# Handshake for the one-hot buffers of the scatter-add stage: four per-buffer semaphores that are counted up by their makers and down by the tensor engine

A Trainium2 kernel in raw Bass, reviewed for correctness before it was run.

## The reference

~~~python
import numpy as np
import jax
import jax.numpy as jnp
def _softmax(x, axis=-1):
    return jax.nn.softmax(x, axis=axis)
def _gelu(x):
    return jax.nn.gelu(x, approximate=True)
def _silu(x):
    return jax.nn.silu(x)
def _sigmoid(x):
    return jax.nn.sigmoid(x)
def _layernorm(x, axis=-1, eps=1e-05):
    m = jnp.mean(x, axis=axis, keepdims=True)
    v = jnp.var(x, axis=axis, keepdims=True)
    return (x - m) / jnp.sqrt(v + eps)
def _scatter_add(tgt, idx, src, axis=0):
    return tgt.at[idx].add(src)
def _segment_sum(src, seg, n):
    return jax.ops.segment_sum(src, seg, n)
kernel_name = 'mk_gnn_resnorm_d1_gnn_r8_c74cbb'
def setup_inputs(seed: int=0):
    np.random.seed(seed)
    _w = jnp.asarray
    def _rec_inputs():
        import jax
        import jax.numpy as jnp
        _gk = jax.random.key(seed)
        x = -0.0003713 + 1 * jax.random.normal(jax.random.fold_in(_gk, 1), (6250, 256), jnp.float32)
        src = jax.random.randint(jax.random.fold_in(_gk, 2), (100000,), 0, 6250, jnp.int32)
        dst = jnp.minimum((6250 * jax.random.uniform(jax.random.fold_in(_gk, 3), (100000,)) ** 2.0).astype(jnp.int32), 49999)
        _o = jnp.argsort(dst, stable=True)
        src = src[_o]
        dst = dst[_o]
        edge_attr_64 = 0.000189758 + 1.00013 * jax.random.normal(jax.random.fold_in(_gk, 12), (100000, 64), jnp.float32)
        return (x, src, dst, edge_attr_64)
    x, src, dst, edge_attr_64 = _rec_inputs()
    def _L0_gnn_setup():
        import jax, jax.numpy as jnp
        import numpy as np
        N_NODES = 6250
        N_EDGES = 100000
        NODE_IN = 256
        EDGE_OUT = 64
        GLOBAL_IN = 128
        NODE_OUT = 256
        HIDDEN = 512
        N_GRAPHS = 64
        key = jax.random.key(seed)
        ks = jax.random.split(key, 8)
        x = jax.random.normal(ks[0], (N_NODES, NODE_IN), dtype=jnp.float32)
        edge_index = jax.random.randint(ks[1], (2, N_EDGES), 0, N_NODES, dtype=jnp.int64)
        edge_attr = jax.random.normal(ks[2], (N_EDGES, EDGE_OUT), dtype=jnp.float32)
        u = jax.random.normal(ks[3], (N_GRAPHS, GLOBAL_IN), dtype=jnp.float32)
        batch = jnp.sort(jax.random.randint(ks[4], (N_NODES,), 0, N_GRAPHS, dtype=jnp.int64))
        in_dim = NODE_IN + EDGE_OUT + GLOBAL_IN
        b1s = 1.0 / np.sqrt(in_dim)
        b2s = 1.0 / np.sqrt(HIDDEN)
        W1 = jax.random.uniform(ks[5], (in_dim, HIDDEN), dtype=jnp.float32, minval=-b1s, maxval=b1s)
        b1 = jnp.zeros((HIDDEN,), dtype=jnp.float32)
        W2 = jax.random.uniform(ks[6], (HIDDEN, NODE_OUT), dtype=jnp.float32, minval=-b2s, maxval=b2s)
        b2 = jnp.zeros((NODE_OUT,), dtype=jnp.float32)
        return {'x': x, 'edge_index': edge_index, 'edge_attr': edge_attr, 'u': u, 'batch': batch, 'W1': W1, 'b1': b1, 'W2': W2, 'b2': b2}
    _L0_gnn_all = _L0_gnn_setup()
    _L0_gnn_in = {k: v for k, v in _L0_gnn_all.items() if k in ('u', 'W1', 'b1', 'W2', 'b2')}
    del _L0_gnn_all
    return {'x': x, 'src': src, 'dst': dst, 'edge_attr_64': edge_attr_64, 'L0_gnn_u': _L0_gnn_in['u'], 'L0_gnn_W1': _L0_gnn_in['W1'], 'L0_gnn_b1': _L0_gnn_in['b1'], 'L0_gnn_W2': _L0_gnn_in['W2'], 'L0_gnn_b2': _L0_gnn_in['b2']}
def reference(x, src, dst, edge_attr_64, L0_gnn_u, L0_gnn_W1, L0_gnn_b1, L0_gnn_W2, L0_gnn_b2):
    import jax
    import jax.numpy as jnp
    def _L0_gnn_ref(x, edge_index, edge_attr, u, batch, W1, b1, W2, b2):
        import jax, jax.numpy as jnp
        import numpy as np
        N_NODES = 6250
        N_EDGES = 100000
        NODE_IN = 256
        EDGE_OUT = 64
        GLOBAL_IN = 128
        NODE_OUT = 256
        HIDDEN = 512
        N_GRAPHS = 64
        n = x.shape[0]
        src = edge_index[0]
        sums = jax.ops.segment_sum(edge_attr, src, num_segments=n)
        counts = jax.ops.segment_sum(jnp.ones((edge_attr.shape[0],), edge_attr.dtype), src, num_segments=n)
        edge_attr_agg = sums / jnp.maximum(counts, 1.0)[:, None]
        u_expanded = u[batch]
        combined = jnp.concatenate([x, edge_attr_agg, u_expanded], axis=1)
        h = jax.nn.relu(combined @ W1 + b1)
        return h @ W2 + b2
    edge_index = jnp.stack([src, dst])
    batch0 = jnp.zeros((6250,), jnp.int32)
    x = _layernorm(x + _L0_gnn_ref(x, edge_index, edge_attr_64, L0_gnn_u, batch0, L0_gnn_W1, L0_gnn_b1, L0_gnn_W2, L0_gnn_b2), axis=-1)
    return x
_drawn_inputs = setup_inputs
def setup_inputs(seed=0):
    import zlib
    import numpy as np
    out = dict(_drawn_inputs(seed))
    spreads = {'L0_gnn_b1': (0.0, 0.1), 'L0_gnn_b2': (0.0, 0.1)}
    factors = {}
    for name, (base, spread) in spreads.items():
        noise = np.random.default_rng([zlib.crc32(name.encode()), seed]).standard_normal(out[name].shape)
        drawn = base * np.exp(spread * noise) if base else spread * noise
        out[name] = jnp.asarray(drawn.astype(out[name].dtype))
    for name, factor in factors.items():
        out[name] = (out[name] * factor).astype(out[name].dtype)
    return out
~~~

## The kernel before

This version passed the check below.

Parts that the change does not touch are left out, as marked.

~~~python
from contextlib import ExitStack
import concourse.bass as bass
from concourse import mybir
F32 = mybir.dt.float32
F32R = mybir.dt.float32r
BF16 = mybir.dt.bfloat16
I16 = mybir.dt.int16
I32 = mybir.dt.int32
U32 = mybir.dt.uint32
U16 = mybir.dt.uint16
U8 = mybir.dt.uint8
ALU = mybir.AluOpType
ACT = mybir.ActivationFunctionType
AX = mybir.AxisListType
P = 128
NODES, DIM = 6250, 256
EDGES, FEAT = 100000, 64
HID = 512
EPS = 1e-5
NP = 125
COLS = NODES // NP
BUCKETS = COLS // 2
ROW = FEAT + 1
XPART = 112
KX = DIM // P
KH = HID // P
FULL = EDGES // P
PART_ROWS = EDGES - FULL * P
BT = 3
CB = 6
CT = BT * CB
PITCH = [FEAT + 2 * h for h in range(3)]
PLANE_AT = CT * PITCH[1]
EDGE_COLS = 2 * PLANE_AT + CT * PITCH[2]
CHUNKS = -(-(FULL + 1) // CT)
TILES = CHUNKS * CT
BATCHES = CHUNKS * CB
HALF_S = CB // 2
HALF_C = CHUNKS // 2
GROUP = 4
SLOTS = GROUP
assert (BT * P + BUCKETS * (GROUP - 1)) // GROUP <= P
MOST_GROUPS = (BT * P + BUCKETS * (GROUP - 1)) // GROUP
PLANE = FEAT + 2
PART = 3 * PLANE
NODE = PLANE + FEAT
GROW = SLOTS * PART
LAST_EDGES = [sum(P if t < FULL - (CHUNKS - 1) * CT else PART_ROWS if t == FULL - (CHUNKS - 1) * CT else 0
                  for t in range(s, CT, CB)) for s in range(CB)]
MOST_ROWS = (CHUNKS - 1) * CB * MOST_GROUPS + sum((n + BUCKETS * (GROUP - 1)) // GROUP for n in LAST_EDGES)
SUPERS = (MOST_ROWS + BUCKETS * (P - 1)) // P
SUPER_PAIRS = -(-SUPERS // 2)
ZERO_SUPER = 2 * SUPER_PAIRS
TRASH = (ZERO_SUPER + 2) * P
TRASH_SLOTS = CB
ZTRASH = TRASH + TRASH_SLOTS * P
CLEARS = BUCKETS + 1
SORT_ROWS = ZTRASH + CLEARS * P
SPARE = P - MOST_GROUPS
SUPER_COLS = -(-SUPERS // P)
PLACES = SLOTS * P
OWN = 1024
assert MOST_GROUPS * GROUP < OWN
E1 = BUCKETS + 1
SOON = 24
MAGIC = 12582912.0
CLEAR_BATCHES = BATCHES - SOON
CLEAR_LAST = CLEARS * P - (SPARE - 1) * CLEAR_BATCHES
assert 0 < CLEAR_LAST <= CLEAR_BATCHES
FAR = 1.0e6
FAR_ROW = 65000.0
BIN = BUCKETS * CT
TILE_BIN = BUCKETS * CB
BANK_COLS = 512 // ROW
PAIR_BANKS = -(-BUCKETS // BANK_COLS)
BANKS = 2 * PAIR_BANKS
PSUM_BUFS = 3
PAIR_BUFS = 8
HOT_BUFS = 4
BODY = 2 * PAIR_BUFS
SUP_TURNS = SUPER_PAIRS // PAIR_BUFS
PLACES_AT_ONCE = 4
assert 2 * SUPER_PAIRS - SUP_TURNS * BODY <= PLACES_AT_ONCE
ACT_SLOT = SLOTS - 1
ACT_OF = 4
ACT_TURN = BODY // ACT_OF * (ACT_OF - 1)
def act_slots(k):
    return k // ACT_OF * (ACT_OF - 1) + min(k % ACT_OF, ACT_OF - 1)
TURN = 3
TURNS = CHUNKS // TURN
assert CHUNKS == TURNS * TURN + 2
X_FIRST = 3
WHERE_CHUNK = 30
X_LAST = COLS - CHUNKS - X_FIRST
LOOK = 11
LOOKS = -(-(BATCHES - SOON) // LOOK)
assert LOOKS + 3 <= CHUNKS
X_COLS = 10
X_PIECES = COLS // X_COLS
X_PIECE = X_COLS * DIM
B2_AHEAD = 3
Z_BUFS = 3
assert X_PIECES * X_COLS == COLS and X_COLS % 2 == 0 and X_COLS // 2 >= B2_AHEAD
STEPS = COLS // 2
PAIR = 10
PAIRS = STEPS // PAIR
NW = 2 * NP
def build(nc, x, src, attr, u, w1, b1, w2, b2, out):
    sorted_rows = nc.dram_tensor("sorted_rows", [SORT_ROWS, GROW], BF16, kind="Internal").ap()
    first_d = nc.dram_tensor("first_d", [BATCHES, E1], U8, kind="Internal").ap()
    jump_d = nc.dram_tensor("jump_d", [BATCHES, E1], U16, kind="Internal").ap()
    clear_d = nc.dram_tensor("clear_d", [CLEARS * P], U32, kind="Internal").ap()
    where_d = nc.dram_tensor("where_d", [2, SUPER_COLS * P], I32, kind="Internal").ap()
# ... lines 114 to 119 left out
    with ctx:
        def sb(name, shape, dt=F32):
            return ctx.enter_context(nc.sbuf_tensor(name, shape, dt))
        def edge_sb(name, shape, dt=F32):
            return edge_ctx.enter_context(nc.sbuf_tensor(name, shape, dt))
        def pb(name, shape, dt=F32):
            return ctx.enter_context(nc.psum_tensor(name, shape, dt))
        def sem(name):
            return ctx.enter_context(nc.semaphore(name))
# ... lines 129 to 199 left out
        H_AT = (COLS * KH * NP * 4 - CHUNKS * BIN * 2) // 4
# ... lines 201 to 210 left out
        EARLY = X_FIRST * KH * NP
# ... lines 212 to 235 left out
        sup_pair = [h_ctx.enter_context(nc.sbuf_tensor(f"sup{k}", [P, 2, SLOTS, PART], BF16)) for k in range(PAIR_BUFS)]
        sup = [sup_pair[k // 2][:, k % 2, :, :] for k in range(BODY)]
        onehot = [h_ctx.enter_context(nc.sbuf_tensor(f"onehot{k}", [P, SLOTS, 2 * P], BF16)) for k in range(HOT_BUFS)]
        apart = [h_ctx.enter_context(nc.sbuf_tensor(f"apart{k}", [P, 2 * P], BF16)) for k in range(2)]
# ... lines 240 to 243 left out
        h_r = [[sb(f"h{b}_{part}", [P, KH * NW], F32R) for part in ("high", "low")] for b in range(2)]
        place_in = [sup[k][:, :, NODE:NODE + 2].bitcast(F32) for k in range(BODY)]
        ps = pb("ps", [P, 8 * 512])
        def bank(k, n=512, at=0):
# ... lines 248 to 264 left out
        s_clear = sem("s_clear")
        s_src = sem("s_src")
        s_node = sem("s_node")
        s_bucket = sem("s_bucket")
        s_count = sem("s_count")
        s_group = sem("s_group")
        s_prefix = sem("s_prefix")
        s_place = sem("s_place")
        s_place_out = sem("s_place_out")
        s_place_in = [sem(f"s_place_in{k}") for k in range(2)]
        s_first_x = sem("s_first_x")
        s_pick = sem("s_pick")
        s_idx = sem("s_idx")
        s_supers = sem("s_supers")
        s_lookup = sem("s_lookup")
        s_where = sem("s_where")
        s_where_out = sem("s_where_out")
        s_where_in = sem("s_where_in")
        s_zero_super = sem("s_zero_super")
        s_clear_out = sem("s_clear_out")
        s_clear_in = sem("s_clear_in")
        s_w = sem("s_w")
        s_b1 = sem("s_b1")
        s_b2 = sem("s_b2")
        s_bias_p = sem("s_bias_p")
        s_bias = sem("s_bias")
        s_attr = [sem(f"s_attr{a}") for a in range(TURN)]
        s_rest = sem("s_rest")
        s_low = sem("s_low")
        s_aux = sem("s_aux")
        s_rank_p = sem("s_rank_p")
        s_pos = sem("s_pos")
        s_perm = sem("s_perm")
        s_sorted = sem("s_sorted")
        s_pay = sem("s_pay")
        s_sent = [sem(f"s_sent{s}") for s in range(CB)]
        s_x = [sem(f"s_x{a}") for a in range(TURN)]
        s_xt_p = sem("s_xt_p")
        s_xt = sem("s_xt")
        s_pre_p = sem("s_pre_p")
        s_pre = sem("s_pre")
        s_sup = [sem(f"s_sup{k}") for k in range(PAIR_BUFS)]
        s_hot_d = sem("s_hot_d")
        s_hot_a = sem("s_hot_a")
        s_apart = sem("s_apart")
        s_added = sem("s_added")
        s_table = sem("s_table")
        s_xs = [sem(f"s_xs{k}") for k in range(X_PIECES)]
        s_xb = sem("s_xb")
        s_own_act = sem("s_own_act")
        s_own_dve = sem("s_own_dve")
        s_w2 = sem("s_w2")
        s_rc = sem("s_rc")
        s_agg = sem("s_agg")
        s_aggt_p = sem("s_aggt_p")
        s_aggt = sem("s_aggt")
        s_mean_hi = sem("s_mean_hi")
        s_mean_lo = sem("s_mean_lo")
        s_h_p = sem("s_h_p")
        s_hsum = sem("s_hsum")
        s_h = sem("s_h")
        s_relu = sem("s_relu")
        s_h_lo = sem("s_h_lo")
        s_w_hi = sem("s_w_hi")
        s_w_lo = sem("s_w_lo")
        s_y = sem("s_y")
        s_z = sem("s_z")
        s_stats = sem("s_stats")
        s_mv = sem("s_mv")
        s_std = sem("s_std")
        s_rstd = sem("s_rstd")
        s_shift = sem("s_shift")
        s_out = sem("s_out")
        s_store = [sem(f"s_store{b}") for b in range(Z_BUFS)]
        PSUM_FREE = PSUM_BUFS
        PERM_FREE = CB
        CONSTS = 18 + SLOTS
        SUP_FREE = BODY
        block = ctx.enter_context(nc.Block())
        @block.sync
        def _(sp):
            sp.wait_ge(s_fill, 1)
            with nc.allow_non_contiguous_dma(reason="one edge per partition"):
                sp.dma_start(src_i[:, 0:FULL], src_main).then_inc(s_src, 16)
                sp.dma_start(src_i[0:PART_ROWS, FULL:FULL + 1],
                             src[FULL * P:EDGES].rearrange("(p o) -> p o", o=1)).then_inc(s_src, 16)
# ... lines 351 to 429 left out
            def find_rows(m, count=PAIR_BUFS):
                sp.load(row_regs[0:count], where_row[0:1, bass.ds(m * PAIR_BUFS + SUPER_COLS * P, count)])
            def super_turn(m, count=PAIR_BUFS, found=False):
                if not found:
                    find_rows(m, count)
                for k in range(count):
                    at = sp.snap(row_regs[k], min_val=0, max_val=ZERO_SUPER * P)
                    sp.wait_ge(s_added, m * BODY + (2 * k + 2))
                    sp.dma_start(sup_pair[k][:, :, :, :].rearrange("p s r w -> p s (r w)"),
                                 sorted_rows[bass.ds(at, 2 * P), :].rearrange("(s p) w -> p s w", p=P)
# ... lines 440 to 442 left out
            for s in range(CB):
                sp.wait_ge(s_sent[s], 16 * CHUNKS)
            super_turn(0, found=True)
            with sp.Fori(1, SUP_TURNS) as m:
                super_turn(m)
# ... lines 448 to 547 left out
        def _(act):
            act.sem_inc(s_pay, PSUM_FREE)
            def node_column(a, c):
                nc.scalar.copy(plane(a, 1)[:, :, FEAT + 1:FEAT + 2], node_at[:, bass.ds(c * CT, CT)].unsqueeze(2)
                               ).then_inc(s_aux, 1)
            def evacuate(c, s, first=False):
                if not first:
                    act.wait_ge(s_sent[s], c * 16)
                act.wait_ge(s_sorted, c * CB + (s + 1 + PERM_FREE))
# ... lines 557 to 561 left out
            def save_pre(d, b=0):
                act.wait_ge(s_pre_p, d + 2)
                act.sem_inc(s_own_act, 1)
                for k in range(KH):
                    last = nc.scalar.activation(pre[:, bass.ds(d * (KH * NP) + k * NP, NP)], pre_p[b][:, k * NP:(k + 1) * NP],
                                                ACT.Identity, bias=hid_bias[:, k:k + 1])
                last.then_inc(s_pre, 1)
            def chunk(c, a, first=False, ahead=True):
                for s in range(CB):
                    if s == CB - 2:
# ... lines 572 to 577 left out
                        node_column((a + 1) % TURN, c + 1)
            act.sem_inc(s_pre_p, 1)
            act.wait_ge(s_const, 1)
            nc.scalar.activation(shift[:, 0, 0:1], ones[:, 0:1], ACT.Identity, bias=1.0)
            act.wait_ge(s_bias_p, 1)
            act.wait_ge(s_b1, 16)
            for k in range(KH):
                nc.scalar.activation(hid_bias[:, k:k + 1], bias_p[:, k:k + 1], ACT.Identity, bias=b1_col[:, k:k + 1]
                                     ).then_inc(s_bias, 1)
            act.wait_ge(s_bias, KH)
            save_xt(0)
            for d in range(1, X_FIRST):
                save_xt(d)
                save_pre(d - 1)
            save_pre(X_FIRST - 1)
            act.wait_ge(s_node, 10)
            act.wait_ge(s_clear, 2 + 4 * TURN)
            node_column(0, 0)
            for a in range(TURN):
                chunk(a, a, first=(a == 0))
            with act.Fori(1, TURNS) as m:
                for a in range(TURN):
                    chunk(m * TURN + a, a)
            chunk(CHUNKS - 2, 0)
            chunk(CHUNKS - 1, 1, ahead=False)
            for n in range(1, X_LAST):
                d = COLS - X_LAST + n
                save_xt(d, n % 2, others=1)
                save_pre(d - 1, (n - 1) % 2)
            save_pre(COLS - 1, (X_LAST - 1) % 2)
            def super_turn(m, count=BODY):
                for k in range(count):
                    if k % ACT_OF == ACT_OF - 1:
                        continue
                    n = act_slots(k)
                    if k % 2 == 0:
                        act.wait_ge(s_sup[k // 2], m * 16 + 16)
                    act.wait_ge(s_added, m * BODY + (k + 1 + SUP_FREE - HOT_BUFS))
                    nc.scalar.activation(apart[n % 2][:, :], node_of[:, :], ACT.Abs, scale=-1.0,
                                         bias=place_in[k][:, ACT_SLOT, :]).then_inc(s_apart, 1)
                    act.wait_ge(s_apart, m * ACT_TURN + (n + 1))
                    nc.scalar.activation(onehot[k % HOT_BUFS][:, ACT_SLOT, :], apart[n % 2][:, :], ACT.Relu, scale=-1.0,
                                         bias=1.0).then_inc(s_hot_a, 1)
            with act.Fori(0, SUP_TURNS) as m:
                super_turn(m)
            super_turn(SUP_TURNS, 2 * SUPER_PAIRS - SUP_TURNS * BODY)
            def save_aggt(g, b):
                act.wait_ge(s_aggt_p, g + (1 + PAIR))
                act.wait_ge(s_h_p, g + 1)
                nc.scalar.copy(aggt[b][:, :], aggt_p[b]).then_inc(s_aggt, 1)
            def relu(g, b):
                act.wait_ge(s_hsum, g * 2 + (2 + 4))
                act.wait_ge(s_y, g + 1)
                act.sem_inc(s_own_act, 1)
                nc.scalar.activation(h_r[b][0][:, :], pre[:, bass.ds(g * (KH * NW), KH * NW)], ACT.Relu).then_inc(s_h, 1)
                act.wait_ge(s_h, g + 1)
                act.sem_inc(s_own_act, 1)
                for c in range(2):
                    half = pre[:, bass.ds(g * (KH * NW) + c * (KH * NP), KH * NP)]
                    nc.scalar.activation(half, half, ACT.Relu).then_inc(s_relu, 1)
            def deviation(g, b):
                act.wait_ge(s_mv, g * 2 + 2)
                nc.scalar.activation(std[0:NP, b, :], mv[0:NP, b, :, 1], ACT.Sqrt,
                                     bias=eps_col[0:NP, :]).then_inc(s_std, 1)
            def normalize(g, b):
                act.wait_ge(s_shift, g + 1)
                whole = z[g % Z_BUFS]
                for c in range(2):
                    nc.scalar.activation(whole[0:NP, c * DIM:(c + 1) * DIM], whole[0:NP, c * DIM:(c + 1) * DIM],
                                         ACT.Identity, scale=rstd[0:NP, b, c:c + 1],
                                         bias=shift[0:NP, b, c:c + 1]).then_inc(s_out, 1)
            def step(g, b, left=STEPS):
                deviation(g, b)
                if left > 3:
                    save_aggt(g + 3, 1 - b)
                if left > 2:
                    relu(g + 2, b)
                normalize(g, b)
            save_aggt(0, 0)
            save_aggt(1, 1)
            relu(0, 0)
            save_aggt(2, 0)
            relu(1, 1)
            for g in range(STEPS):
                step(g, g % 2, STEPS - g)
        @block.tensor
        def _(pe):
            pe.sem_inc(s_sorted, PERM_FREE)
            pe.sem_inc(s_pre, 1)
            def transpose_x(d, x_rows, b=0):
                for k in range(KX):
                    last = nc.tensor.transpose(xt_p[b][:, k * NP:(k + 1) * NP], x_rows[:, k * P:(k + 1) * P],
                                               ident[0:NP, 0:NP])
                last.then_inc(s_xt_p, 1)
            def first_layer_x(d, b=0, others=0):
                pe.wait_ge(s_xt, d + 1)
                pe.wait_ge(s_pre, d + (1 - others))
                for k in range(KH):
                    for c in range(KX):
                        last = nc.tensor.matmul(pre_p[b][:, k * NP:(k + 1) * NP], w1x[:, c, k * P:(k + 1) * P],
                                                xt[b][:, c, :], start=(c == 0), stop=(c == KX - 1))
                last.then_inc(s_pre_p, 1)
            def keep_going(n):
                for k in range(n):
                    nc.tensor.matmul(bank(3), ones[:, :], ones[:, 0:1].to_broadcast([P, 512]), start=True, stop=True)
            pe.wait_ge(s_const, 1)
            keep_going(32)
# ... lines 685 to 687 left out
            for k in range(KH):
                last = nc.tensor.matmul(bias_p[:, k:k + 1], w1u[:, k * P:(k + 1) * P], u_col[:, :],
                                        start=True, stop=True)
            last.then_inc(s_bias_p, 1)
            def transpose_first(d):
                transpose_x(d, x_first[0:NP, d * DIM:(d + 1) * DIM])
# ... lines 694 to 703 left out
            for c in range(HALF_C, CHUNKS):
                last = count(c)
            last.then_inc(s_count, 1)
            first_layer_x(1)
            transpose_first(2)
# ... lines 709 to 711 left out
            nc.tensor.matmul(before_p[0:CHUNKS, :, :], tri_strict[0:CHUNKS, 0:CHUNKS], groups_b[0:CHUNKS, :, :],
                             start=True, stop=False)
            for k in range(CB - 1):
                last = nc.tensor.matmul(
                    before_p[0:CHUNKS, k + 1:CB, :], ones[0:CHUNKS, 0:CHUNKS],
                    groups_b[0:CHUNKS, k, :].unsqueeze(1).to_broadcast([CHUNKS, CB - 1 - k, BUCKETS]),
                    start=False, stop=(k == CB - 2))
            last.then_inc(s_prefix, 1)
            def rank(c):
                hots = in_bucket[:, bass.ds(c * BIN, BIN)]
                nc.tensor.matmul(rank_p, tri[:, :], hots, start=True, stop=False)
                for t in range(1, BT):
                    nc.tensor.matmul(rank_p[:, t * TILE_BIN:BIN], ones[:, :], hots[:, 0:(BT - t) * TILE_BIN],
                                     start=False, stop=False)
                begin = first_b[:, :, :].rearrange("c b s -> c (b s)").unsqueeze(1).to_broadcast([P, BT, TILE_BIN])
                nc.tensor.matmul(rank_p.rearrange("p (t n) -> p t n", t=BT),
                                 group_size[:, bass.ds(c, 1)].to_broadcast([P, P]), begin,
                                 start=False, stop=True).then_inc(s_rank_p, 1)
            def sort_batch(c, a, s):
                pe.wait_ge(s_perm, c * CB + (s + 1))
# ... lines 732 to 734 left out
                for r in range(SLOTS):
                    for t in range(BT):
                        places = perm[s][:, t, r * P:(r + 1) * P]
                        last = nc.tensor.matmul(slot_p[s % PSUM_BUFS][r].rearrange("p (h f) -> p h f", f=PLANE), places,
                                                parts(a, t * CB + s), start=(t == 0 and r % 2 == 0),
                                                stop=(t == BT - 1 and r % 2 == 1))
                last.then_inc(s_sorted, 1)
            def chunk(c, m, a, ranks=True, first=False):
                pe.wait_ge(s_aux, c + 1)
                for s in range(CB - 2):
                    sort_batch(c, a, s)
                pe.wait_ge(s_pos, c + 2 if ranks else CHUNKS)
                if first:
                    pe.wait_ge(s_x[a], m * 32 + 32)
                    transpose_x(c + X_FIRST, x_stage[a][0:NP, :])
                first_layer_x(c + X_FIRST)
                following = (a + 1) % TURN
                pe.wait_ge(s_x[following], m * 32 + (32 if following else 64))
                transpose_x(c + (1 + X_FIRST), x_stage[following][0:NP, :])
                sort_batch(c, a, CB - 2)
# ... lines 755 to 758 left out
            pe.wait_ge(s_clear, 2 + 4 * TURN)
            pe.wait_ge(s_xt, X_FIRST)
            pe.wait_ge(s_place, 1)
            rank(0)
            first_layer_x(2)
            pe.wait_ge(s_pos, 1)
            rank(1)
            for a in range(TURN):
                chunk(a, 0, a, first=(a == 0))
            with pe.Fori(1, TURNS) as m:
                for a in range(TURN):
                    chunk(m * TURN + a, m, a)
            chunk(CHUNKS - 2, TURNS, 0, ranks=False)
            chunk(CHUNKS - 1, TURNS, 1, ranks=False)
            pe.wait_ge(s_pay, BATCHES - 2 + PSUM_FREE)
            pe.sem_inc(s_added, SUP_FREE)
            def clear_table(k):
                nc.tensor.matmul(table_p[k], zeros[:, :], zeros[:, 0:1].to_broadcast([P, table_p[k].shape[1]]),
                                 start=True, stop=False)
            for n in range(1, X_LAST):
                d = COLS - X_LAST + n
                a = (d - X_FIRST) % TURN
                pe.wait_ge(s_x[a], (d - X_FIRST) // TURN * 32 + 32)
                transpose_x(d, x_stage[a][0:NP, :], n % 2)
                first_layer_x(d - 1, (n - 1) % 2, others=min(n - 1, 1))
            pe.wait_ge(s_pay, BATCHES + PSUM_FREE)
            for k in range(2, BANKS - 2):
                clear_table(k)
            first_layer_x(COLS - 1, (X_LAST - 1) % 2, others=1)
            clear_table(0)
            clear_table(BANKS - 2)
            pe.wait_ge(s_pre, COLS)
            clear_table(1 if X_LAST % 2 else BANKS - 1)
            pe.wait_ge(s_pre, COLS + 1)
            clear_table(BANKS - 1 if X_LAST % 2 else 1)
            pe.wait_ge(s_where_in, 16)
            table_regs = [pe.alloc_register(f"table_reg{k}") for k in range(BODY)]
            def find_tables(k, at):
                pe.load(table_regs[k:k + PLACES_AT_ONCE], where_row[0:1, bass.ds(at, PLACES_AT_ONCE)])
            def super_turn(m, count=BODY):
                for k in range(count):
                    at = pe.snap(table_regs[k], min_val=0, max_val=(PAIR_BANKS - 1) * 1024 + (BANK_COLS - 1) * ROW)
                    pe.wait_ge(s_hot_d, m * BODY + (k + 1))
                    if k % ACT_OF != ACT_OF - 1:
                        pe.wait_ge(s_hot_a, m * ACT_TURN + act_slots(k + 1))
                    for r in range(SLOTS):
                        for h in range(2):
                            for part, width in ((0, FEAT), (1, FEAT), (2, ROW)):
                                last = nc.tensor.matmul(ps[:, bass.ds(at + h * 512, width)],
                                                        onehot[k % HOT_BUFS][:, r, h * P:(h + 1) * P],
                                                        sup[k][:, r, part * PLANE:part * PLANE + width],
                                                        start=False, stop=False)
                        if r == 0 and k % PLACES_AT_ONCE == 2 and count == BODY:
                            following = k - 2 + PLACES_AT_ONCE
                            find_tables(following % BODY, m * BODY + following)
                    last.then_inc(s_added, 1)
            find_tables(0, 0)
            with pe.Fori(0, SUP_TURNS) as m:
                super_turn(m)
            super_turn(SUP_TURNS, 2 * SUPER_PAIRS - SUP_TURNS * BODY)
            for k in range(BANKS):
                last = nc.tensor.matmul(table_p[k], zeros[:, :], zeros[:, 0:1].to_broadcast([P, table_p[k].shape[1]]),
                                        start=False, stop=True)
            last.then_inc(s_table, 1)
            pe.wait_ge(s_w_lo, 2)
            pe.wait_ge(s_agg, 4)
            pe.sem_inc(s_aggt_p, PAIR)
            pe.sem_inc(s_h_p, 2)
            pe.sem_inc(s_y, 2)
            def transpose_means(g, b):
                if g >= 2:
                    pe.wait_ge(s_aggt, g - 1)
                pe.wait_ge(s_mean_lo, g // 2 + 1)
                for c in range(2):
                    both = mean_parts[g // 2 % 2][0:NP, g % 2 * 2 + c, :, :].rearrange("p s f -> p (s f)")
                    last = nc.tensor.transpose(aggt_p[b][:, c * NP:(c + 1) * NP], both.bitcast(F32), ident[0:NP, 0:NP])
                last.then_inc(s_aggt_p, 1)
            def first_layer_edges(g, b):
                pe.wait_ge(s_aggt, g + 1)
                if g == 1:
                    pe.wait_ge(s_agg, 6)
                pe.wait_ge(s_hsum, g * 2 + 2)
                for k in range(KH):
                    at = k // 2 * 512 + k % 2 * NW
                    nc.tensor.matmul(h_p[b][:, at:at + NW], w1er[0][:, k * P:(k + 1) * P], aggt[b][:, :],
                                     start=True, stop=False)
                    last = nc.tensor.matmul(h_p[b][:, at:at + NW], w1er[1][:, k * P:(k + 1) * P], aggt[b][:, :],
                                            start=False, stop=True)
                last.then_inc(s_h_p, 1)
            def second_layer(g, b):
                if g == 0:
                    pe.wait_ge(s_agg, BANKS)
                pe.wait_ge(s_h, g + 1)
                pe.wait_ge(s_z, g * 2 + 2)
                for c in range(2):
                    for part in range(2):
                        if part == 1:
                            pe.wait_ge(s_h_lo, g * 2 + (c + 1 + 4))
                        for k in range(KH):
                            at = (c * KH + k) * NP
                            for w_part in range(2 - part):
                                last = nc.tensor.matmul(y_p[b][0:NP, c * DIM:(c + 1) * DIM],
                                                        h_r[b][part][:, at:at + NP],
                                                        w2r[w_part][:, k * DIM:(k + 1) * DIM],
                                                        start=(part == k == w_part == 0), stop=(part == 1 and k == KH - 1))
                last.then_inc(s_y, 1)
            transpose_means(0, 0)
            transpose_means(1, 1)
# ... lines 867 to 874 left out
        def _(dve):
# ... lines 876 to 978 left out
            def find_rows(k, lo, hi):
# ... lines 980 to 987 left out
                dve.wait_ge(s_pick, 7 + 2 * k)
                rows = P if k == 0 else MOST_GROUPS
                nc.vector.scalar_tensor_tensor(idx[0:rows, lo:hi], picked[0:rows, lo:hi], lane[0:rows, 0:1],
                                               trash[0:rows, lo:hi], ALU.add, ALU.min).then_inc(s_idx, 1)
            place(0)
            def find_places(c, s):
                dve.wait_ge(s_pos, c + 1)
                dve.wait_ge(s_sorted, c * CB + (s + 1))
                for t in range(BT):
                    last = nc.vector.tensor_scalar(perm[s][:, t, :], place_of[:, :],
                                                   pos[:, bass.ds(c * CT + (t * CB + s), 1)], None, ALU.is_equal)
                last.then_inc(s_perm, 1)
            def chunk(c, a, loaded, look=None):
                ahead = (a + 1) % TURN
                find_places(c, 0)
                if loaded is not None:
                    rest(0, ahead, loaded)
                find_places(c, 1)
                if c == 0:
                    low_part(0, 1, 0)
                if loaded is not None:
                    low_part(c + 1, 0, ahead)
                find_places(c, 2)
                if loaded is not None:
                    rest(1, ahead, loaded)
                find_places(c, 3)
                if loaded is not None:
                    low_part(c + 1, 1, ahead)
                find_places(c, 4)
                find_places(c, 5)
                if loaded is not None:
                    place(c + 1)
                if c == 0:
                    constants()
                if look is not None:
                    find_rows(*look)
            chunk(0, 0, 16, (0, 0, SOON))
# ... lines 1025 to 1037 left out
            nc.vector.tensor_tensor(zidx[:, :], zrow[:, :], ztrash[:, :], ALU.min).then_inc(s_idx, 1)
            def look(c):
                return c, SOON + (c - 1) * LOOK, min(SOON + c * LOOK, BATCHES)
            def find_supers():
                nc.vector.tensor_tensor(passed[:, :, :],
                                        super_of[:, 1:E1].unsqueeze(1).to_broadcast([P, SUPER_COLS, BUCKETS]),
                                        super_f[:, :].unsqueeze(2).to_broadcast([P, SUPER_COLS, BUCKETS]), ALU.is_le
                                        ).then_inc(s_lookup, 1)
                nc.vector.tensor_scalar(beyond[:, :], super_f[:, :], 2.0, super_of[:, BUCKETS:E1], ALU.mult, ALU.is_ge
                                        ).then_inc(s_lookup, 1)
                dve.wait_ge(s_lookup, 6)
                nc.vector.tensor_reduce(bucket_at[:, :], passed[:, :, :], AX.X, ALU.add).then_inc(s_lookup, 1)
                nc.vector.scalar_tensor_tensor(beyond[:, :], beyond[:, :], FAR, super_f[:, :], ALU.mult, ALU.add
                                               ).then_inc(s_lookup, 1)
                dve.wait_ge(s_lookup, 8)
                nc.vector.tensor_scalar(where[:, 1, :], beyond[:, :], float(ZERO_SUPER // 2), float(2 * P), ALU.min,
                                        ALU.mult).then_inc(s_where, 1)
                nc.vector.tensor_scalar(column[:, :], bucket_at[:, :], float(BUCKETS - 1), None, ALU.min).then_inc(s_lookup, 1)
                dve.wait_ge(s_lookup, 9)
                nc.vector.tensor_scalar(bank_at[:, :], column[:, :], 1.0 / BANK_COLS, -0.5 + 0.5 / BANK_COLS, ALU.mult,
                                        ALU.add).then_inc(s_lookup, 1)
                dve.wait_ge(s_lookup, 10)
                nc.vector.tensor_scalar(bank_at[:, :], bank_at[:, :], MAGIC, MAGIC, ALU.add, ALU.subtract
                                        ).then_inc(s_lookup, 1)
                nc.vector.tensor_scalar(column[:, :], column[:, :], float(ROW), None, ALU.mult).then_inc(s_lookup, 1)
                dve.wait_ge(s_lookup, 12)
                nc.vector.scalar_tensor_tensor(where[:, 0, :], bank_at[:, :], float(1024 - BANK_COLS * ROW), column[:, :],
                                               ALU.mult, ALU.add).then_inc(s_where, 1)
            for c in range(1, CHUNKS - 2):
                if c == WHERE_CHUNK:
                    find_supers()
                chunk(c, c % TURN, ((c + 1) // TURN + 1) * 16, look(c) if c <= LOOKS else None)
            chunk(CHUNKS - 2, (CHUNKS - 2) % TURN, 16 * (TURNS + 2))
            chunk(CHUNKS - 1, (CHUNKS - 1) % TURN, None)
            def super_turn(m, count=BODY):
                for k in range(count):
                    if k % 2 == 0:
                        dve.wait_ge(s_sup[k // 2], m * 16 + 16)
                    dve.wait_ge(s_added, m * BODY + (k + 1 + SUP_FREE - HOT_BUFS))
                    for r in range(SLOTS if k % ACT_OF == ACT_OF - 1 else ACT_SLOT):
                        last = nc.vector.tensor_scalar(onehot[k % HOT_BUFS][:, r, :], node_of[:, :], place_in[k][:, r, :],
                                                       None, ALU.is_equal)
                    last.then_inc(s_hot_d, 1)
            with dve.Fori(0, SUP_TURNS) as m:
                super_turn(m)
            super_turn(SUP_TURNS, 2 * SUPER_PAIRS - SUP_TURNS * BODY)
            dve.sem_inc(s_hsum, 4)
            dve.sem_inc(s_z, 4)
            for b in range(Z_BUFS):
                dve.sem_inc(s_store[b], 32)
            dve.wait_ge(s_table, 1)
            def table_bank(k):
                lo = k // 2 * BANK_COLS
                hi = min(lo + BANK_COLS, BUCKETS)
                return lo, hi, table_p[k].rearrange("p (c r) -> p c r", r=ROW)
            counts = rcount[:, :].rearrange("p (b h) -> p h b", h=2)
            for k in range(BANKS):
                lo, hi, sums = table_bank(k)
                nc.vector.tensor_scalar(counts[:, k % 2, lo:hi].unsqueeze(2), sums[:, :, FEAT:ROW], 1.0, None, ALU.max
                                        ).then_inc(s_rc, 1)
            dve.wait_ge(s_rc, BANKS)
            nc.vector.reciprocal(rcount[:, :], rcount[:, :]).then_inc(s_rc, 1)
            dve.wait_ge(s_rc, BANKS + 1)
            dve.wait_ge(s_w_lo, 2)
            mean_of = means[:, :].rearrange("p (b h f) -> p h b f", h=2, f=FEAT)
            def mean(k):
                lo, hi, sums = table_bank(k)
                nc.vector.tensor_tensor(mean_of[:, k % 2, lo:hi, :], sums[:, :, 0:FEAT],
                                        counts[:, k % 2, lo:hi].unsqueeze(2).to_broadcast([P, hi - lo, FEAT]),
                                        ALU.mult).then_inc(s_agg, 1)
            def hidden_sum(g, b):
                dve.wait_ge(s_h_p, g + 3)
                both = pre[:, bass.ds(g * (2 * KH * NP), 2 * KH * NP)].rearrange("p (c k n) -> p k c n", c=2, n=NP)
                for r in range(2):
                    nc.vector.tensor_tensor(
                        both[:, 2 * r:2 * r + 2, :, :],
                        h_p[b][:, r * 512:r * 512 + 2 * NW].rearrange("p (k c n) -> p k c n", k=2, c=2),
                        both[:, 2 * r:2 * r + 2, :, :], ALU.add).then_inc(s_hsum, 1)
            def split_means(q):
                b, n = q % 2, min(4, COLS - q * 4)
                if q >= 2:
                    dve.wait_ge(s_aggt_p, 2 * q - 2 + PAIR)
                whole = means[0:NP, q * 4 * FEAT:(q * 4 + n) * FEAT].rearrange("p (c f) -> p c f", f=FEAT)
                high, low = mean_parts[b][0:NP, 0:n, 0, :], mean_parts[b][0:NP, 0:n, 1, :]
                nc.vector.tensor_copy(high, whole).then_inc(s_mean_hi, 1)
# ... lines 1123 to 1164 left out
_INS = ["x", "src", "edge_attr_64", "L0_gnn_u", "L0_gnn_W1", "L0_gnn_b1", "L0_gnn_W2", "L0_gnn_b2"]
def kernel(**inputs):
# ... lines 1167 to 1169 left out
    from concourse.bass_utils import run_bass_kernel_spmd as _run
    nc = _bacc.Bacc("TRN2", target_bir_lowering=False, num_devices=1)
    arrays, args = {}, []
    for name in _INS:
        a = _np.ascontiguousarray(inputs[name])
        arrays[f"in_{name}"] = a
        args.append(nc.dram_tensor(f"in_{name}", a.shape, _mybir.dt.from_np(a.dtype), kind="ExternalInput").ap())
    out = nc.dram_tensor("out_0", (NODES, DIM), F32, kind="ExternalOutput").ap()
# ... lines 1178 to 1181 left out
~~~

## The change

The scatter-add loop lets the vector and scalar engines build one-hot tiles in four rotating buffers, and the tensor engine multiplies them into the PSUM table. The change replaces two ever-growing counters by one semaphore per buffer, which rises by one for each maker of the tile. The tensor engine waits for the constant 1 or 2, and its first matmul on the tile takes the same amount off again. The tensor engine's waits inside the loop then need no value computed from the trip number.

~~~diff
--- before.py
+++ after.py
@@ -303,10 +303,9 @@
         s_xt = sem("s_xt")
         s_pre_p = sem("s_pre_p")
         s_pre = sem("s_pre")
         s_sup = [sem(f"s_sup{k}") for k in range(PAIR_BUFS)]
-        s_hot_d = sem("s_hot_d")
-        s_hot_a = sem("s_hot_a")
+        s_hot = [sem(f"s_hot{k}") for k in range(HOT_BUFS)]
         s_apart = sem("s_apart")
         s_added = sem("s_added")
         s_table = sem("s_table")
         s_xs = [sem(f"s_xs{k}") for k in range(X_PIECES)]
@@ -616,9 +615,9 @@
                     nc.scalar.activation(apart[n % 2][:, :], node_of[:, :], ACT.Abs, scale=-1.0,
                                          bias=place_in[k][:, ACT_SLOT, :]).then_inc(s_apart, 1)
                     act.wait_ge(s_apart, m * ACT_TURN + (n + 1))
                     nc.scalar.activation(onehot[k % HOT_BUFS][:, ACT_SLOT, :], apart[n % 2][:, :], ACT.Relu, scale=-1.0,
-                                         bias=1.0).then_inc(s_hot_a, 1)
+                                         bias=1.0).then_inc(s_hot[k % HOT_BUFS], 1)
             with act.Fori(0, SUP_TURNS) as m:
                 super_turn(m)
             super_turn(SUP_TURNS, 2 * SUPER_PAIRS - SUP_TURNS * BODY)
             def save_aggt(g, b):
@@ -797,18 +796,21 @@
                 pe.load(table_regs[k:k + PLACES_AT_ONCE], where_row[0:1, bass.ds(at, PLACES_AT_ONCE)])
             def super_turn(m, count=BODY):
                 for k in range(count):
                     at = pe.snap(table_regs[k], min_val=0, max_val=(PAIR_BANKS - 1) * 1024 + (BANK_COLS - 1) * ROW)
-                    pe.wait_ge(s_hot_d, m * BODY + (k + 1))
-                    if k % ACT_OF != ACT_OF - 1:
-                        pe.wait_ge(s_hot_a, m * ACT_TURN + act_slots(k + 1))
+                    makers = 1 if k % ACT_OF == ACT_OF - 1 else 2
+                    pe.wait_ge(s_hot[k % HOT_BUFS], makers)
+                    taken = False
                     for r in range(SLOTS):
                         for h in range(2):
                             for part, width in ((0, FEAT), (1, FEAT), (2, ROW)):
                                 last = nc.tensor.matmul(ps[:, bass.ds(at + h * 512, width)],
                                                         onehot[k % HOT_BUFS][:, r, h * P:(h + 1) * P],
                                                         sup[k][:, r, part * PLANE:part * PLANE + width],
                                                         start=False, stop=False)
+                                if not taken:
+                                    last.then_inc(s_hot[k % HOT_BUFS], -makers)
+                                    taken = True
                         if r == 0 and k % PLACES_AT_ONCE == 2 and count == BODY:
                             following = k - 2 + PLACES_AT_ONCE
                             find_tables(following % BODY, m * BODY + following)
                     last.then_inc(s_added, 1)
@@ -1076,9 +1078,9 @@
                     dve.wait_ge(s_added, m * BODY + (k + 1 + SUP_FREE - HOT_BUFS))
                     for r in range(SLOTS if k % ACT_OF == ACT_OF - 1 else ACT_SLOT):
                         last = nc.vector.tensor_scalar(onehot[k % HOT_BUFS][:, r, :], node_of[:, :], place_in[k][:, r, :],
                                                        None, ALU.is_equal)
-                    last.then_inc(s_hot_d, 1)
+                    last.then_inc(s_hot[k % HOT_BUFS], 1)
             with dve.Fori(0, SUP_TURNS) as m:
                 super_turn(m)
             super_turn(SUP_TURNS, 2 * SUPER_PAIRS - SUP_TURNS * BODY)
             dve.sem_inc(s_hsum, 4)
~~~

## The check

The check is the build for the chip, then a run in the instruction-level simulator with its race detector on. The run must end, and the outputs must be finite and agree with the reference within bounds. The ways it can end:

A. it passes
B. a data race: two accesses to the same memory (SBUF, PSUM or DRAM) that nothing orders, a PSUM bank conflict among them
C. a semaphore race: a wait that different increments can meet, or an increment or clear that is not ordered with a wait and can change what the wait sees
D. deadlock or hang: instructions wait on each other for ever, whether the build finds the cycle, the simulator stops, or the run times out
E. NaN or inf turns up in an output or on the way
F. wrong values: finite, but they differ from the reference by more than the check allows
G. a read of memory that was never written or still holds another tile's data, or an access out of bounds
H. the build refuses the kernel: no space, an operand or instruction that the hardware rules do not allow, or a check of the builder such as low-precision accumulation
I. the chip stops the program with an error

## The review, before the run

Sizes. `CHUNKS` = 44 and `MOST_ROWS` = 29752, so `SUPERS` = 257 and `SUPER_PAIRS` = 129. `SUP_TURNS` = 16, and 2 tiles remain after the loop. That makes 258 tiles.

Counts. `BODY` = 16 and `HOT_BUFS` = `ACT_OF` = 4, so buffer 3 always has one maker and buffers 0 to 2 always have two. The vector engine gives 258 increments. The scalar engine gives 16·12 + 2 = 194. The tensor engine takes off 64·1 + 194·2 = 452, which is the sum. The two tail tiles use buffers 0 and 1 with two makers each. No count is lost, so this does not hang by arithmetic.

Makers against the decrement. Both makers of tile k+4 wait for `s_added` at `m * BODY + (k + 1 + SUP_FREE - HOT_BUFS)`, which for that tile means that tile k's last matmul has completed. Matmuls complete in program order, so the decrement on tile k's first matmul has landed before either maker raises the semaphore again. One maker cannot supply both counts of a wait for 2. Safe.

Overwriting of `onehot` and `sup`. The makers and the DMA queue still wait on `s_added`, as before. The tensor engine learns of the `sup` load through its makers, which waited on `s_sup`. Safe if each wait is met by the right increments.

The tensor engine's own wait against its own decrement. This is the doubtful place. For one buffer the value runs 1, 2, 0, 1, 2. The wait for tile k+4 is `pe.wait_ge(s_hot[k % HOT_BUFS], makers)`, with the same constant as tile k's wait. It is right only if tile k's decrement has landed first. Otherwise it is met by tile k's two old increments.

The decrement sits on `last.then_inc(s_hot[k % HOT_BUFS], -makers)`, so it fires when that matmul completes. The wait comes later in the same stream, but program order is not completion. The PSUM page of the Trainium skill says the sequencer only waits for earlier instructions to be dispatched, not completed.

The other waits in between do not close the gap. Passing tile k+3's wait proves that its makers saw `s_added` for tile k-1. That says nothing about tile k's first matmul. The tensor engine never waits on `s_added` itself. Tile k+4's makers do wait for tile k, but that helps only if the wait is met by them, which is the question.

Time makes the bad case unlikely. Between the decrement and the next wait on that buffer stand 95 matmuls, four tiles of 4·2·3 less the decrementing one, against the 64-deep queue described on the TensorE page. The values in a run should therefore be right. A detector that looks for ordering rather than time still sees one wait that either generation of increments can meet. The old code had no such ambiguity, since `s_hot_d` and `s_hot_a` only grew and each wait had its own target. The scalar engine's `act.wait_ge(s_apart, ...)` on its own result suggests that same-engine completion has to be proved here.

Negative increment. Every visible `then_inc` before the change uses 1 or 16, and larger counts go through `sem_inc`. A negative argument may be refused by the builder, and nothing shown settles it. The first and last matmuls of a tile are different instructions, so neither carries two updates.

Deadlock. `find_tables` is unchanged and the first trip starts with the four `s_hot` semaphores at 0 and `s_added` raised by `SUP_FREE`. Safe.

Semaphores in number. Two go and four come, with about a hundred in use of 256. Safe.

Numerics, shapes and PSUM. Operands, widths, `start`/`stop` flags and bank addresses are unchanged. Safe.

Least trust: the reuse of one constant threshold on `s_hot[k % HOT_BUFS]`, with only tensor-engine program order between the decrement and the next wait.

A 33%, B 6%, C 42%, D 3%, E 0%, F 1%, G 1%, H 13%, I 1%.

Forecast: C.

## The result

The version failed with a semaphore race.

~~~text
SemaphoreRace: PE (I-8679) waits for semaphore $161 s_hot0 >= 2 but is not ordered after PE (I-4080) (decremented it to 0), which can make it false again: on hardware the wait may pass before that, after it, or never.
~~~

## The repair

A later version passed the same check. Against the failing version:

~~~diff
--- before.py
+++ after.py
@@ -793,29 +793,26 @@
             pe.wait_ge(s_where_in, 16)
             table_regs = [pe.alloc_register(f"table_reg{k}") for k in range(BODY)]
             def find_tables(k, at):
                 pe.load(table_regs[k:k + PLACES_AT_ONCE], where_row[0:1, bass.ds(at, PLACES_AT_ONCE)])
             def super_turn(m, count=BODY):
                 for k in range(count):
                     at = pe.snap(table_regs[k], min_val=0, max_val=(PAIR_BANKS - 1) * 1024 + (BANK_COLS - 1) * ROW)
                     makers = 1 if k % ACT_OF == ACT_OF - 1 else 2
                     pe.wait_ge(s_hot[k % HOT_BUFS], makers)
-                    taken = False
+                    pe.sem_inc(s_hot[k % HOT_BUFS], -makers)
                     for r in range(SLOTS):
                         for h in range(2):
                             for part, width in ((0, FEAT), (1, FEAT), (2, ROW)):
                                 last = nc.tensor.matmul(ps[:, bass.ds(at + h * 512, width)],
                                                         onehot[k % HOT_BUFS][:, r, h * P:(h + 1) * P],
                                                         sup[k][:, r, part * PLANE:part * PLANE + width],
                                                         start=False, stop=False)
-                                if not taken:
-                                    last.then_inc(s_hot[k % HOT_BUFS], -makers)
-                                    taken = True
                         if r == 0 and k % PLACES_AT_ONCE == 2 and count == BODY:
                             following = k - 2 + PLACES_AT_ONCE
                             find_tables(following % BODY, m * BODY + following)
                     last.then_inc(s_added, 1)
             find_tables(0, 0)
             with pe.Fori(0, SUP_TURNS) as m:
                 super_turn(m)
             super_turn(SUP_TURNS, 2 * SUPER_PAIRS - SUP_TURNS * BODY)
             for k in range(BANKS):
~~~

## Which parts matter

Each of these was run through the same check:

- only the part of the repair at lines 810 to 812 (from `if not taken:`) of the failing version: failed with a data race ("RaceCondition: Single-core race (core 0) / READ(sup2) without proper synchronization with prior op WRITE(sup2) that updates s_sup2 to 16, but this READ only waited on s_sup2 >= 0. The prior op is SDMA packets on HWDGE queue of SP (qSPDynamicHW) engines 0,1,2,3,4,5,6,7,8,9,10,11,12,13,14,15 (#170 on engine 0). / Prior Instruction I-397 :  SP DMACopy out=[dt.bfloat16@sup2_set:[[1584, 128], [792, 2], [1, 792]], R64[SP_bcreg0_lo:SP_bcreg0_hi]] in=[dt.bfloat16@sorted_rows_set:R[SP_tmp_395][[792, 128], [101376, 2], [1, 792]], R64[SP_bcreg0_lo:SP_bcreg0_hi]] qu")

## Why

The fault lies in two lines of the tensor engine's `super_turn`. One is the wait `pe.wait_ge(s_hot[k % HOT_BUFS], makers)`. The other is the decrement `last.then_inc(s_hot[k % HOT_BUFS], -makers)` on the tile's first matmul.

Take `s_hot[0]`. Its tiles have `k % 4 == 0`, so `makers` is 2 each time. The scalar and vector engines raise it to 2, the tensor engine's wait passes, and the tile's first matmul takes 2 off. Four tiles later the same wait asks for 2 again.

That later wait may only be met by two new increments, so the old decrement has to have landed first. It is attached to a matmul and fires when that matmul completes. The Trainium skill's PSUM page says that the sequencer waits only for earlier instructions to be dispatched, so the later wait's place in the stream proves nothing about that completion. This matches the message: a wait for `s_hot0 >= 2` "is not ordered after" a PE instruction that "decremented it to 0".

No other wait supplies the order, and the gap is one matmul wide. The makers of tile j wait until `s_added`, which starts at `SUP_FREE` = 16, reaches j+1+16-4, so tiles up to j-4 are done. Passing the wait of tile k+3 therefore proves tile k-1 complete. The decrement sits on tile k's first matmul, the very next one. The makers of tile k+4 do wait for tile k, but only the wait in doubt would bring that knowledge to the tensor engine.

The repair puts `pe.sem_inc(s_hot[k % HOT_BUFS], -makers)` directly after the wait and removes the decrement from the matmul. The same page counts semaphore operations among the sequencer's own instructions. The stream is then wait, decrement, later wait, with no completion to hope for.

Taking the count off before the matmuls run frees nothing early. The makers still wait for `s_added`, which rises with the tile's last matmul, after the `sem_inc` in the stream. So new increments also come after the decrement. The evidence supports a cure rather than a silenced check: the order is now there, and the later version passed.

The run of a part shows that a decrement is needed. With only the three lines from `if not taken:` deleted, nothing lowers the semaphores. The first reuse of a buffer is tile 4, which waits on `s_hot[0]`, already at 2 from tile 0. Tile 4 reads `sup[4]`, which is a half of `sup_pair[2]`. That run failed with a data race on `sup2`, whose load was known only as `s_sup2 >= 0`. The tensor engine never waits on `s_sup` in `super_turn`; it relied on the makers' waits, and a stale pass loses that. The printed message stops before naming the reader, so the tensor engine as reader is inferred from the code.

Adding the `sem_inc` while keeping the old decrement was not run. The removal of `taken = False` is bookkeeping. `find_tables`, the matmul operands and the makers' code are the same in the repaired version, so the repair did not need to touch them.

The message names only `s_hot0`. The other three semaphores have the same shape and presumably the same fault, but no run reports them. Which trips I-4080 and I-8679 belong to is not shown.

## On a chip

Harm looks unlikely but no wait in the code rules it out: if the wait passed on the stale count, the tensor engine could multiply a one-hot tile not yet rebuilt, or a `sup` tile not yet loaded, and add wrong sums. The decrementing matmul and 95 more are issued before the next wait on that buffer, against a tensor queue 64 deep, so in practice the decrement should land in time. This rests on the code's counts and on the skill's statements of queue depth and dispatch; no chip run is shown.

## The review in hindsight

The review was right, in letter and in cause. The step that decided it was: "It is right only if tile k's decrement has landed first. Otherwise it is met by tile k's two old increments." It then separated program order from completion, and checked whether the intermediate waits could stand in. They reach only tile k-1.

It also kept the timing argument apart from the ordering argument. It expected right values from the distance in matmuls and still forecast the race.

The worry about a negative increment, at 13% for H, turned out empty. The failing version reached the simulator with `then_inc(..., -makers)`, and the repaired version passed with a negative `sem_inc`. The review had said that nothing shown settled this, which was fair.

## What to carry to other kernels

When growing counters are replaced by a semaphore that is counted up and down and compared with the same constant each time, check that every decrement is ordered before the next wait on that semaphore, even when both are on one engine. A decrement attached to an engine instruction fires at its completion, and a later wait in the same stream is not ordered after it by program order alone. Placing the decrement as a semaphore operation directly after the wait passed here, with the buffer itself still released by a completion signal (`s_added`). Dropping the decrement altogether let waits pass on stale counts, and the run failed with a data race.
